# Selective state-space layer with residual, then routed mixture-of-experts feed-forward

A Trainium2 kernel in raw Bass, and a series of changes to it. Each change is traced through the code, then its result is given.

The kernel walks the sequence in 52 segments of up to 10 steps, six to a window, and keeps the states of three segments in the ring `h`, where each state row has 11 columns. For a segment Pool writes the input products into `h`, DVE scans them with the decay factors held in PSUM, and `restart` puts the scaled last column into the next slot. The scanned states are then multiplied in place by C: DVE takes states 0 to CP0 - 1 from the banks that `spread_c` fills, and Pool takes the rest from `cc4` in `c_last`. PE adds the products over the states in `sum_y`, DVE gates the result, and later parts project, normalise, route and run the experts. Counting semaphores such as `gscan`, `cm_done`, `cp_done` and `y_done` order the engines.

## The inputs

The reference program's inputs, by name, type and shape:

~~~text
L0_attn_x: float32 [8, 512, 128]
L0_attn_norm_w: float32 [128]
L0_attn_W_in: float32 [512, 128]
L0_attn_conv_w: float32 [256, 1, 4]
L0_attn_conv_b: float32 [256]
L0_attn_W_dt: float32 [256, 256]
L0_attn_b_dt: float32 [256]
L0_attn_W_B: float32 [16, 256]
L0_attn_W_C: float32 [16, 256]
L0_attn_A_log: float32 [256, 16]
L0_attn_D_param: float32 [256]
L0_attn_W_out: float32 [128, 256]
L0_attn_residual_scale: float32 []
L0_ffn_Wg: float32 [128, 16]
L0_ffn_w1: float32 [16, 128, 512]
L0_ffn_w2: float32 [16, 512, 128]
~~~

## The kernel

This version passes the check below. Parts that the changes do not touch are left out, as marked.

~~~python
from contextlib import ExitStack
import concourse.bass as bass
from concourse import mybir
ALU = mybir.AluOpType
ACT = mybir.ActivationFunctionType
AX_X = mybir.AxisListType.X
F32 = mybir.dt.float32
BF16 = mybir.dt.bfloat16
I32 = mybir.dt.int32
P = 128
SEG = 10
SLOT = SEG + 1
SPW = 6
HALF = 3
WIN = SPW * SEG
COLS = WIN + 1
TAPS = 4
GRID = WIN + TAPS
RING = 3
LNK = 6
EPS_LN, EPS_RMS = 1e-5, 1e-6
NO_TOKEN = 65536.0
MAX_NORM = 20.0
E_MAX = 2.0 ** 57
def at_least(eng, sem, n):
    if isinstance(n, int) and n <= 0:
        return
    eng.wait_ge(sem, n)
def mamba_moe(nc, x, norm_w, W_in, conv_w, conv_b, W_dt, b_dt, W_B, W_C, A_log, D_param, W_out,
              residual_scale, Wg, w1, w2, out):
    B, T, DM = x.shape
    DI, NST = A_log.shape
    E, _, F = w1.shape
    H = DI // P
    RH = NST * B
    ROWS = H * RH
    NSEG = (T + SEG - 1) // SEG
    NWIN = (NSEG + SPW - 1) // SPW
    TILES = B * GRID // P
    TOK = B * T
    NT = TOK // P
    CAP = (TOK + E - 1) // E
    FC = F // P
    CT = CAP // P
    assert DM == P and TILES * P == 512 and CAP == 256 and NWIN == 9 and B * SEG * H == 160
    BS = B * SEG
    GRAN = [(0, 82), (82, 128), (128, 210), (210, ROWS)]
    NG = len(GRAN)
    SQROW = 208
    CP0 = 12
    CGRP = [(0, 6), (6, 12)]
    NP = NST - CP0
    with ExitStack() as ctx:
        def sb(name, shape, dt=F32):
            return ctx.enter_context(nc.sbuf_tensor(name, shape, dt))
        def sem(name):
            return ctx.enter_context(nc.semaphore(name))
        def dram(name, shape):
            return nc.dram_tensor(name, shape, F32, kind="Internal").ap()
        xpad = dram("xpad", (TOK + GRID, DM))
        b_d = dram("b_d", (NWIN, SPW, NST, BS))
        c_d = dram("c_d", (NWIN, SPW, NP, BS))
        cdg_d = dram("cdg_d", (2, SPW, CP0, CP0, BS))
        b0_d = dram("b0_d", (NST, B))
        xx_d = dram("xx_d", (NWIN, P, TILES * DM))
        rows_d = dram("rows_d", (TOK, 2 * DM))
# ... lines 67 to 95 left out
        h = sb("h", [P, RING, ROWS * SLOT])
        scr = sb("scr", [P, RING * (NST + NP) * BS])
        bb = scr[:, 0:RING * NST * BS].rearrange("p (r c) -> p r c", r=RING)
        cc4 = scr[:, RING * NST * BS:].rearrange("p (r c) -> p r c", r=RING)
        sqb = sb("sqb", [P, ROWS])
        b0s = sb("b0s", [P, B])
# ... lines 102 to 121 left out
        u = sb("u", [P, 2, H, B * COLS])
        bsb = sb("bsb", [P, SPW, B, SEG])
        b0b = sb("b0b", [P, NST, B])
        cs = sb("cs", [NST, SPW * BS])
        cdg = sb("cdg", [P, 2, CP0 * BS])
        yg = sb("yg", [P, 2, H, B, GRID])
        h2b = sb("h2b", [P, TILES, DM])
        h2T = sb("h2T", [P, TILES, P])
        lgb = sb("lgb", [P, TILES, E])
        ps = ctx.enter_context(nc.psum_tensor("ps", [P, 8, 512], F32))
        CBANK = (3, 4)
        YB, PA, PB = 5, 6, 7
        FCOL = H * BS
        NCOL = FCOL + B
        LCOL = NCOL + H * NST
        def cols(t, hf):
            return t[:, hf, :].rearrange("p (b c) -> p b c", b=B)
        def rows(t, r):
            return t[:, r, :].rearrange("p (r c) -> p r c", c=SLOT)
        def bank(k):
            return ps[:, k, :]
        def bankc(k):
            return ps[:, k, 0:B * COLS]
        def region(G):
            if G % 2:
                return ps[:, 2, :]
            return ps[:, 0:2, :].rearrange("p k c -> p (k c)")
# ... lines 149 to 154 left out
        ld_cc = [sem(f"ld_cc{r}") for r in range(RING)]
        ld_cd = [sem(f"ld_cd{r}") for r in range(2)]; st_cz = sem("st_cz"); st_cd = sem("st_cd")
        st_pad = sem("st_pad"); st_b = sem("st_b"); st_c = sem("st_c"); st_b0 = sem("st_b0"); st_xx = sem("st_xx")
        st_x1 = sem("st_x1"); st_lg = sem("st_lg")
        const_pool = sem("const_pool"); const_dve = sem("const_dve"); asc_s = sem("asc_s")
        taps_ready = sem("taps_ready"); wtr_done = sem("wtr_done"); w_ready = sem("w_ready")
        rs_s = sem("rs_s"); da_zero = sem("da_zero")
        ln_stat = sem("ln_stat"); ln_small = sem("ln_small"); xx_made = sem("xx_made"); xn_ready = sem("xn_ready")
        xT_done = sem("xT_done"); xnT_ready = sem("xnT_ready")
        xh_done = sem("xh_done"); g_done = sem("g_done"); x_read = sem("x_read"); tg_done = sem("tg_done")
        xc_ready = sem("xc_ready"); sg_made = sem("sg_made")
        dt_done = sem("dt_done"); bc_done = sem("bc_done"); dt_read = sem("dt_read"); e_capped = sem("e_capped")
        ln_step = sem("ln_step"); dt_step = sem("dt_step")
        cs_ready = sem("cs_ready"); bsb_ready = sem("bsb_ready"); b0_ready = sem("b0_ready")
        u_done = sem("u_done")
        tanh_done = sem("tanh_done")
        exp_done = sem("exp_done"); bm_done = sem("bm_done"); gscan = sem("gscan")
        sq_done = sem("sq_done"); nrm_done = sem("nrm_done")
        s8_ready = sem("s8_ready"); fac_done = sem("fac_done")
        pow_done = sem("pow_done"); nrt_done = sem("nrt_done"); rec_done = sem("rec_done")
        h0_ready = sem("h0_ready"); cb_done = sem("cb_done"); cm_done = sem("cm_done"); cp_done = sem("cp_done"); cp_step = sem("cp_step")
        y_done = sem("y_done"); yg_done = sem("yg_done"); pre_done = sem("pre_done")
        op_done = sem("op_done"); x1_done = sem("x1_done"); st2_done = sem("st2_done")
        rstd2_done = sem("rstd2_done"); h2_ready = sem("h2_ready"); h2T_done = sem("h2T_done")
        h2T_ready = sem("h2T_ready"); lg_done = sem("lg_done"); lg_ready = sem("lg_ready")
        stat_step = sem("stat_step"); stat2_step = sem("stat2_step")
        N_WLOAD = 11
        LAST_SEGS = NSEG - SPW * (NWIN - 1)
        LS = NSEG - 1
        LAST_STEPS = T - SEG * LS
        assert LAST_STEPS == 2
        last_done = sem("last_done")
        def steps(S):
            return LAST_STEPS if S == LS else SEG
        def ybank(S):
            return 2 if S == LS else YB
        def residual(o):
            return (xx, xnb) if o == NWIN - 1 else (xxr, h2b)
        def place_of(S):
            return S // SPW, S % SPW
        dAf = scr[:]
        hf_ = h[:].rearrange("p r c -> p (r c)")
        NS = E * CT
        def take(area, start, *shape):
            n = 1
            for d in shape:
                n *= d
            flat = area[:, start:start + n]
            names = "abcd"[:len(shape)]
            pat = " ".join(names)
            sizes = {c: d for c, d in zip(names, shape)}
            return (flat if len(shape) == 1 else flat.rearrange(f"p ({pat}) -> p {pat}", **sizes)), start + n
        WR = 4
        o = 0
# ... lines 209 to 221 left out
        AHEAD = 6
# ... lines 223 to 256 left out
        PRE, SLOTS, GATES = 0, 6, 7
# ... lines 258 to 269 left out
        LOCH = 4
# ... lines 271 to 273 left out
            def weights(e, k):
                sp.dma_start(w1s[:, k, :], w1[bass.ds(e, 1)].rearrange("o m f -> (o m) f")).then_inc(ld_we[k], 16)
                sp.dma_start(w2s[:, k], w2[bass.ds(e, 1)].rearrange("o (c p) m -> (o p) c m", p=P)).then_inc(ld_we[k], 16)
# ... lines 277 to 284 left out
        def pool_tail(pool):
# ... lines 286 to 293 left out
            def scatter(e):
                for t in range(CT):
                    i = CT * e + t
                    pool.indirect_dma_start(outr, bass.IndirectOffsetOnAxis(ap=sidx[:, i:i + 1], axis=0),
                                            fin[:, e % WR, t, :], None,
                                            bounds_check=TOK - 1, oob_is_err=False).then_inc(scattered[e % WR], 16)
            pool.wait_ge(hi_ready, 1)
            pool.tensor_tensor(idw[:, :, 1, :], ohhi, place.unsqueeze(2).to_broadcast([P, NT, NS]), ALU.mult).then_inc(places_in, 1)
            pool.wait_ge(st_x1, 96 * NWIN)
            pool.wait_ge(idx_ready, 1)
# ... lines 304 to 314 left out
            def turn_in(e, q):
                act.wait_ge(xeT_done, e + 1)
                at_least(act, up_done, 2 * (e - 1))
                act.copy(xTs[:, q, :], ps[:, q, 0:CAP]).then_inc(xeT_ready, 1)
            def relu(e, q):
                act.wait_ge(up_done, 2 * e + 1)
                at_least(act, down_done, e - 1)
                act.activation(hTs[:, q, 0:2].rearrange("p c s -> p (c s)"), ps[:, 2 + 2 * q, :],
                               ACT.Relu).then_inc(relu_a, 1)
            def keep_xx(e, k):
                at_least(act, fin_made, e - WR + 1)
                act.copy(xxe[:, k], xs[:, k, :, DM:2 * DM]).then_inc(xxe_ready, 1)
# ... lines 327 to 343 left out
        def dve_tail(dve):
# ... lines 345 to 347 left out
            def step(ins):
                n[0] += 1
                ins.then_inc(rt, 1)
                dve.wait_ge(rt, n[0])
# ... lines 352 to 360 left out
            step(dve.tensor_reduce(mx, v3(lga), AX_X, ALU.max))
            dve.tensor_tensor(v3(em), v3(lga), mx.unsqueeze(2).to_broadcast([P, NT, E]), ALU.subtract).then_inc(em_ready, 1)
            dve.wait_ge(em_ready, 1)
            step(dve.scalar_tensor_tensor(out=v3(cand), in0=v3(em), scalar=0.0, in1=iom.unsqueeze(1).to_broadcast([P, NT, E]),
# ... lines 365 to 370 left out
            dve.wait_ge(pre_mm, 1)
            dve.tensor_scalar(totp, ps[:, PRE, 0:E], -1.0, None, ALU.add).then_inc(pre_read, 1)
            dve.wait_ge(pre_read, 1)
            step(dve.tensor_tensor(e3(cand), e3(cum), totp.unsqueeze(2).to_broadcast([P, E, NT]), ALU.add))
# ... lines 375 to 379 left out
            dve.tensor_tensor(ohhi, iot.unsqueeze(1).to_broadcast([P, NT, NS]),
                              tile_no.unsqueeze(2).to_broadcast([P, NT, NS]), ALU.is_equal).then_inc(hi_ready, 1)
            dve.wait_ge(hi_ready, 1)
            dve.tensor_scalar(idw[:, :, 0, :], ohhi, part1, None, ALU.mult).then_inc(hi_ready, 1)
# ... lines 384 to 386 left out
            step(dve.tensor_reduce(held, ps[:, SLOTS, 0:2 * NS].rearrange("p (f c) -> p c f", c=NS), AX_X, ALU.add))
            dve.tensor_scalar(gidx[:], held, float(-NT), 0.0, ALU.add, ALU.max).then_inc(idx_ready, 1)
            dve.wait_ge(ex_done, 1)
            step(dve.tensor_reduce(se, v3(ex), AX_X, ALU.add))
# ... lines 391 to 398 left out
            dve.scalar_tensor_tensor(out=sidx[:], in0=held, scalar=float(-NT), in1=empty,
                                     op0=ALU.add, op1=ALU.add).then_inc(idx_ready, 1)
            def relu(e, q):
                dve.wait_ge(up_done, 2 * e + 2)
                at_least(dve, down_done, e - 1)
                dve.tensor_scalar(hTs[:, q, 2:4].rearrange("p c s -> p (c s)"), ps[:, 3 + 2 * q, :], 0.0, None,
                                  ALU.max).then_inc(relu_b, 1)
# ... lines 406 to 416 left out
            dve.tensor_reduce(gs, ps[:, GATES, 0:3 * NS].rearrange("p (f c) -> p c f", c=NS), AX_X,
                              ALU.add).then_inc(gs_ready, 1)
            dve.wait_ge(gs_ready, 1)
            take_out(0, 0, 0)
# ... lines 421 to 447 left out
            def gates():
                pe.wait_ge(gtw_done, 3)
                for k in range(NT):
                    ins = pe.matmul(ps[:, GATES, 0:3 * NS], ohlo[:, k, :], gtw[:, k].rearrange("p f c -> p (f c)"),
                                    start=(k == 0), stop=(k == NT - 1))
                ins.then_inc(gates_done, 1)
            def turn(e, k, loads):
                pe.wait_ge(gathered[k], 16 * CT * loads)
                at_least(pe, xeT_ready, e - 1)
                for t in range(CT):
                    ins = pe.transpose(ps[:, k % 2, t * P:(t + 1) * P], xs[:, k, t, 0:DM], ident[:])
                ins.then_inc(xeT_done, 1)
# ... lines 460 to 507 left out
        def _(sp):
# ... lines 509 to 511 left out
            def load_x_direct(t0, n, j0):
                for q in range(2):
                    sp.dma_start(xt[q * GRID + j0:q * GRID + j0 + n, :, :], xq[q, t0:t0 + n]).then_inc(ld_x, 16)
# ... lines 515 to 520 left out
            sp.dma_start(bdt[:], b_dt.rearrange("(k p) -> p k", p=P), allow_slow_non_contiguous=True).then_inc(ld_w, 16)
            sp.dma_start(dpar[:], D_param.rearrange("(k p) -> p k", p=P), allow_slow_non_contiguous=True).then_inc(ld_w, 16)
            sp.dma_start(asc[:], A_log.rearrange("(k p) n -> p k n", p=P)).then_inc(ld_w, 16)
            sp.dma_start(nw[:], norm_w.rearrange("(p o) -> p o", o=1)).then_inc(ld_w, 16)
            sp.dma_start(rs[:], residual_scale.unsqueeze(0).to_broadcast([P, 1])).then_inc(ld_w, 16)
            sp.dma_start(wg_s[:], Wg).then_inc(ld_w, 16)
            sp.wait_ge(const_dve, 5)
            sp.dma_start(z[0:NST, 14 * P:16 * P], W_C).then_inc(ld_bc, 16)
            sp.dma_start(z[32:32 + NST, 14 * P:16 * P], W_B).then_inc(ld_bc, 16)
            sp.dma_start(xpad[0:TOK, :].rearrange("(r k) m -> r (k m)", r=P),
                         x.rearrange("b (r k) m -> (b r) (k m)", r=P // B)).then_inc(st_pad, 16)
            sp.wait_ge(const_dve, 6)
            sp.dma_start(xpad[TOK:TOK + GRID, :],
                         yg[0:GRID, 0, 0, 0:DM // GRID, :].rearrange("p b t -> p (b t)")).then_inc(st_pad, 16)
            sp.wait_ge(const_dve, 7)
            sp.dma_start(cdg_d.rearrange("q s k n c -> (q s k n c)").rearrange("(p c) -> p c", p=P),
                         cdg[:].rearrange("p q c -> p (q c)")[:, 0:2 * SPW * CP0 * CP0 * BS // P]).then_inc(st_cz, 16)
            def store_xx(v):
                sp.wait_ge(xx_made, v + 1)
                sp.dma_start(xx_d[v], xx[:].rearrange("p i m -> p (i m)")).then_inc(st_xx, 16)
            def store_bc(v):
                sp.wait_ge(bsb_ready, v + 1)
                sp.dma_start(b_d[v].rearrange("s n c -> n s c"),
                             bsb[32:32 + NST].rearrange("p s b t -> p s (b t)")).then_inc(st_b, 16)
                sp.wait_ge(cs_ready, v + 1)
                sp.dma_start(c_d[v].rearrange("s n c -> n s c"),
                             cs[CP0:NST, :].rearrange("p (s c) -> p s c", c=BS)).then_inc(st_c, 16)
                at_least(sp, cb_done, 2 * SPW * (v - 1))
                if v == 0:
                    sp.wait_ge(st_cz, 16)
                d = cdg_d[v % 2]
                d = bass.AP(tensor=d.tensor, offset=d.offset,
                            ap=[[(CP0 + 1) * BS, CP0], [CP0 * CP0 * BS, SPW], [1, BS]])
                sp.dma_start(d, cs[0:CP0, :].rearrange("p (s c) -> p s c", c=BS)).then_inc(st_cd, 16)
            def spread_b(S):
                w, s = place_of(S)
                at_least(sp, bm_done, 4 * (S - RING + 1))
                sp.wait_ge(st_b, 16 * (w + 1))
                sp.dma_start(bb[:, S % RING, :], b_d[w, s].rearrange("(o n) c -> o (n c)", o=1)
                             .to_broadcast([P, NST * BS])).then_inc(ld_bb[S % RING], 16)
            def load_cd(S):
                w, s = place_of(S)
                at_least(sp, cb_done, 2 * (S - 1))
                sp.wait_ge(st_cd, 16 * (w + 1))
                sp.dma_start(cdg[0:CP0, S % 2, :],
                             cdg_d[w % 2, s].rearrange("k n c -> k (n c)")).then_inc(ld_cd[S % 2], 16)
            def spread_cp(S):
                w, s = place_of(S)
                at_least(sp, cp_done, S - RING + 1)
                sp.wait_ge(st_c, 16 * (w + 1))
                sp.dma_start(cc4[:, S % RING, :], c_d[w, s].rearrange("(o n) c -> o (n c)", o=1)
                             .to_broadcast([P, NP * BS])).then_inc(ld_cc[S % RING], 16)
            def load_x(v):
                sp.wait_ge(xx_made, v)
# ... lines 575 to 580 left out
            def load_xx(o):
                at_least(sp, st_x1, 96 * o)
                sp.wait_ge(st_xx, 16 * (o + 1))
                sp.dma_start(xxr[:].rearrange("p i m -> p (i m)"), xx_d[o]).then_inc(ld_xx, 16)
# ... lines 585 to 593 left out
            def store_lg(o, n):
                sp.wait_ge(lg_ready, o + 1)
                for q in range(2):
                    d = lg_d[bass.ds(WIN * o + q * T, (TILES - 1) * 2 * T + n), :]
                    d = bass.AP(tensor=d.tensor, offset=d.offset,
                                ap=[[E, n], [2 * T * E, TILES], [1, E]])
                    sp.dma_start(d, lgb[q * GRID + 3:q * GRID + 3 + n, :, :]).then_inc(st_lg, 16)
# ... lines 601 to 606 left out
            sp.dma_start(b0b[:].rearrange("p n b -> p (n b)"),
                         b0_d.rearrange("(o n) b -> o (n b)", o=1).to_broadcast([P, NST * B])).then_inc(ld_b0, 16)
            store_bc(0)
            spread_b(0)
# ... lines 611 to 616 left out
            for S in range(NSEG):
# ... lines 618 to 631 left out
                if s == 3 and w + 3 < NWIN:
                    load_x(w + 3)
                if s == (3 if w == NWIN - 1 else 4) and w >= 1:
                    store_out(w - 1, WIN)
            store_lg(NWIN - 2, WIN)
# ... lines 637 to 642 left out
        def _(pool):
# ... lines 644 to 648 left out
            def ln_pool(v, part):
# ... lines 650 to 654 left out
                def step(ins):
                    n[0] += 1
                    ins.then_inc(ln_small, 1)
                    pool.wait_ge(ln_small, LNK * v + n[0])
                if part == 0:
                    step(pool.tensor_tensor(lnp[:, 6:8, :], mv[:, :, 1].unsqueeze(1).to_broadcast([P, 2, TILES]),
                                            eps2[:], ALU.add))
                    step(pool.tensor_tensor(lnp[:, 0, :], lnp[:, 6, :], neghalf_e[:], ALU.pow))
                elif part == 1:
                    step(pool.tensor_tensor(lnp[:, 1, :], lnp[:, 7, :], neghalf_e[:], ALU.pow))
                    step(pool.tensor_tensor(nmean, mv[:, :, 0], minus4[:], ALU.mult))
                else:
                    step(pool.tensor_tensor(lnp[:, 2:4, :], nmean.unsqueeze(1).to_broadcast([P, 2, TILES]),
                                            lnp[:, 0:2, :], ALU.mult))
                    step(pool.tensor_tensor(a1, lnp[:, 0, :], ones4[:], ALU.add))
            def make_u(v, hf):
                pool.wait_ge(dt_step, 2 * (v + 1))
                pool.wait_ge(xc_ready, 2 * v + hf + 1)
                at_least(pool, bm_done, 4 * SPW * (v - 1))
                pool.tensor_tensor(u[:, v % 2, hf, :], dtb[:, v % 2, hf, :], xc[:, v % 3, hf, :],
                                   ALU.mult).then_inc(u_done, 1)
            def products(S, halves=range(H)):
# ... lines 677 to 679 left out
                at_least(pool, y_done, S - RING + 1)
                at_least(pool, h0_ready, S - RING + 2)
                hr = rows(h, S % RING)
                nn = NST // 2
                for hf in halves:
                    us = cols(u[:, w % 2], hf)[:, :, SEG * s + 1:SEG * s + 1 + SEG]
                    for n0 in (0, nn):
                        o = hr[:, hf * RH + n0 * B:hf * RH + (n0 + nn) * B, 1:SLOT]
                        pool.tensor_tensor(
                            o.rearrange("p (n b) t -> p n b t", b=B),
                            us.unsqueeze(1).to_broadcast([P, nn, B, SEG]),
                            bb[:, S % RING, n0 * BS:(n0 + nn) * BS].rearrange("p (n b t) -> p n b t", b=B, t=SEG),
                            ALU.mult).then_inc(bm_done, 1)
            def c_last(S):
                pool.wait_ge(ld_cc[S % RING], 16 * (S // RING + 1))
                pool.wait_ge(gscan, NG * (S + 1))
                if S == LS:
                    pool.wait_ge(last_done, 1)
                n = steps(S)
                m = rows(h, S % RING).rearrange("p (f r) t -> p f r t", f=H)[:, :, CP0 * B:NST * B, 0:n]
                pool.tensor_tensor(m, m, cc4[:, S % RING, :].rearrange("p (r t) -> p r t", t=SEG)[:, :, 0:n]
                                   .unsqueeze(1).to_broadcast([P, H, NP * B, n]), ALU.mult).then_inc(cp_step, 1)
                pool.wait_ge(cp_step, S + 1)
                a, b = m[:, :, 0:2 * B, :], m[:, :, 2 * B:4 * B, :]
                pool.tensor_tensor(a, a, b, ALU.add).then_inc(cp_done, 1)
            def root(k):
                pool.wait_ge(s8_ready, k + 1)
                pool.tensor_tensor(nrm8[:], s8[:], half_e[:], ALU.pow).then_inc(pow_done, 1)
                pool.wait_ge(pow_done, k + 1)
                pool.tensor_tensor(nrt8[:], nrm8[:], guard8[:], ALU.add).then_inc(nrt_done, 1)
            def out_pool(o):
                pool.wait_ge(st2_done, o + 1)
                pool.tensor_tensor(ve2[:], mv2[:, :, 1], eps_ln, ALU.add).then_inc(rstd2_done, 1)
                pool.tensor_tensor(nmean2[:], mv2[:, :, 0], minus4[:], ALU.mult).then_inc(rstd2_done, 1)
                pool.wait_ge(rstd2_done, 4 * o + 1)
                pool.tensor_tensor(rstd2[:], ve2[:], neghalf_e[:], ALU.pow).then_inc(rstd2_done, 1)
                pool.wait_ge(rstd2_done, 4 * o + 3)
                pool.tensor_tensor(nbias2[:], nmean2[:], rstd2[:], ALU.mult).then_inc(rstd2_done, 1)
            pool.wait_ge(const_dve, 6)
            for part in range(3):
# ... lines 720 to 732 left out
            for hf in range(H):
                pool.tensor_tensor(sqb[:, hf * RH:(hf + 1) * RH].rearrange("p (n b) -> p n b", b=B),
                                   cols(u[:, 0], hf)[:, :, 0].unsqueeze(1).to_broadcast([P, NST, B]),
                                   b0b[:], ALU.mult).then_inc(pre_done, 1)
            root(0)
# ... lines 738 to 768 left out
        def _(act):
# ... lines 770 to 778 left out
            def evac_xT(v):
                act.wait_ge(xT_done, v + 1)
                at_least(act, g_done, 2 * v)
                act.copy(xnT[:].rearrange("p b t -> p (b t)"), bank(PA)).then_inc(xnT_ready, 1)
            def decay(G):
                S, g = G // NG, G % NG
                w, s = place_of(S)
                if g == 0:
                    act.wait_ge(tanh_done, 2 * w + (1 if s < HALF else 2))
                at_least(act, gscan, G - 1)
                r0, r1 = GRAN[g]
# ... lines 790 to 800 left out
            def norm_x(v):
                act.wait_ge(ln_small, LNK * (v + 1))
                at_least(act, xT_done, v)
                for i in range(TILES):
                    ins = act.activation(xnb[:, i, :], xt[:, i, :], ACT.Identity, scale=lnp[:, 1, i:i + 1],
                                         bias=lnp[:, 3, i:i + 1])
                ins.then_inc(xn_ready, 1)
            def add_norm(v):
                at_least(act, st_xx, 16 * v)
                for i in range(TILES):
                    ins = act.activation(xx[:, i, :], xt[:, i, :], ACT.Identity, scale=lnp[:, 4, i:i + 1],
                                         bias=lnp[:, 2, i:i + 1])
                ins.then_inc(xx_made, 1)
# ... lines 814 to 821 left out
            def tanh_gate(v, hf):
                act.wait_ge(g_done, 2 * v + hf + 1)
                if hf == 0:
                    at_least(act, yg_done, SPW * (v - 1))
                act.activation(sgn[:, v % 2, hf, :], bankc((PA, PB)[hf]), ACT.Tanh).then_inc(tg_done, 1)
            def exp_dt(v, hf):
                at_least(act, u_done, H * (v - 1))
                act.wait_ge(dt_done, 2 * v + hf + 1)
                act.activation(dtb[:, v % 2, hf, :], bankc((PA, PB)[hf]), ACT.Exp,
                               bias=bdt[:, hf:hf + 1]).then_inc(dt_read, 1)
# ... lines 832 to 845 left out
            def log_dt(v):
                act.wait_ge(e_capped, v + 1)
                act.activation(dtb[:, v % 2], dtb[:, v % 2], ACT.Ln, bias=1.0).then_inc(ln_step, 1)
            def clamp_dt(v):
                act.wait_ge(ln_step, v + 1)
                act.activation(dtb[:, v % 2], dtb[:, v % 2], ACT.Tanh, scale=0.5 / 0.0495,
                               bias=spb[:, 0:1]).then_inc(dt_step, 1)
            def scale_dt(v):
                act.wait_ge(dt_step, 2 * v + 1)
                act.activation(dtb[:, v % 2], dtb[:, v % 2], ACT.Copy, scale=0.0495 / 0.5, bias=0.0505).then_inc(dt_step, 1)
                act.wait_ge(dt_step, 2 * (v + 1))
# ... lines 857 to 868 left out
            def evac_h2T(o):
                act.wait_ge(h2T_done, o + 1)
                at_least(act, lg_done, o)
                act.copy(h2T[:].rearrange("p i m -> p (i m)"), bank(PB)).then_inc(h2T_ready, 1)
# ... lines 873 to 990 left out
        def _(dve):
# ... lines 992 to 1006 left out
            dve.memset(ones_w[:], 1.0)
            dve.memset(cdg[:], 0.0).then_inc(const_dve, 1)
            def ln_stats(v, src, b6, m2, ready, count, step, done):
                dve.wait_ge(ready, count)
# ... lines 1011 to 1018 left out
            def ln_in(v):
                ln_stats(v, xt, bst, mv, ld_x, 32 * (v + 1), stat_step, ln_stat)
# ... lines 1021 to 1032 left out
            def make_xc(v, hf):
                dve.wait_ge(x_read, 2 * v + hf + 1)
                dve.scalar_tensor_tensor(out=xc[:, v % 3, hf, :], in0=thx[:, hf, :], scalar=1.0,
                                         in1=xc[:, v % 3, hf, :], op0=ALU.add, op1=ALU.mult).then_inc(xc_ready, 1)
            def cap_e(v):
                dve.wait_ge(dt_read, 2 * (v + 1))
                dve.tensor_scalar(dtb[:, v % 2], dtb[:, v % 2], E_MAX, None, ALU.min).then_inc(e_capped, 1)
            def make_gate(v, hf):
                dve.wait_ge(tg_done, 2 * v + hf + 1)
                dve.scalar_tensor_tensor(out=sgn[:, v % 2, hf, :], in0=sgn[:, v % 2, hf, :], scalar=1.0,
                                         in1=bankc((PA, PB)[hf]), op0=ALU.add, op1=ALU.mult).then_inc(sg_made, 1)
            def take_norm(k):
                dve.wait_ge(nrm_done, k + 1)
                dve.tensor_reduce(s8[:], ps[0:B, YB, NCOL:NCOL + H * NST], AX_X, ALU.add).then_inc(s8_ready, 1)
            def factor(k):
                dve.wait_ge(nrt_done, k + 1)
                dve.reciprocal(fac8[:], nrt8[:]).then_inc(rec_done, 1)
            def restart(k, last):
                dve.wait_ge(fac_done, k + 1)
                at_least(dve, y_done, k - RING + 1)
                dve.scalar_tensor_tensor(
                    out=rows(h, k % RING)[:, :, 0].rearrange("p (r b) -> p r b", b=B),
                    in0=ps[:, YB, FCOL:FCOL + B].unsqueeze(1).to_broadcast([P, H * NST, B]), scalar=1.0,
                    in1=last.rearrange("p (r b) -> p r b", b=B), op0=ALU.min, op1=ALU.mult).then_inc(h0_ready, 1)
            def gate_y(S):
                w, s = place_of(S)
                dve.wait_ge(y_done, S + 1)
                dve.wait_ge(sg_made, 2 * (w + 1))
                if s == 0:
                    at_least(dve, op_done, w - 1)
                n = steps(S)
                dve.tensor_tensor(
                    yg[:, w % 2].rearrange("p h b t -> p (h b) t")[:, :, 3 + SEG * s:3 + SEG * s + n],
                    ps[:, ybank(S), 0:H * B * n].rearrange("p (r t) -> p r t", t=n),
                    sgn[:, w % 2].rearrange("p h (b c) -> p (h b) c", c=COLS)[:, :, SEG * s:SEG * s + n],
                    ALU.mult).then_inc(yg_done, 1)
            def scan(S, g):
                G = NG * S + g
                dve.wait_ge(exp_done, G + 1)
                dve.wait_ge(bm_done, 4 * S + (2, 2, 4, 4)[g])
                if g == 0:
                    dve.wait_ge(h0_ready, S + 1)
                r0, r1 = GRAN[g]
                hs = h[:, S % RING, r0 * SLOT:r1 * SLOT]
                dve.tensor_tensor_scan(hs, region(G)[:, 0:(r1 - r0) * SLOT], hs, 0.0, ALU.mult, ALU.add).then_inc(gscan, 1)
            def last_step():
                dve.wait_ge(h0_ready, LS + 1)
                dve.wait_ge(nrm_done, LS + 1)
                hr = rows(h, LS % RING)
                for g in range(NG):
                    G = NG * LS + g
                    r0, r1 = GRAN[g]
                    dve.wait_ge(exp_done, G + 1)
                    dve.tensor_tensor(sqb[:, r0:r1], hr[:, r0:r1, 0],
                                      region(G)[:, 0:(r1 - r0) * SLOT].rearrange("p (r c) -> p r c", c=SLOT)[:, :, 1],
                                      ALU.mult).then_inc(gscan, 1)
                dve.wait_ge(gscan, NG * NSEG)
                dve.wait_ge(bm_done, 4 * NSEG)
                dve.tensor_tensor(hr[:, :, 1], hr[:, :, 1], sqb[:], ALU.add).then_inc(last_done, 1)
            def c_mult(S, j, n0, n1):
                dve.wait_ge(cb_done, 2 * S + j + 1)
                if S == LS:
                    dve.wait_ge(last_done, 1)
                else:
                    dve.wait_ge(gscan, NG * (S + 1))
                bk, c0, n = CBANK[j], (n0 - CGRP[j][0]) * BS, steps(S)
                m = rows(h, S % RING).rearrange("p (f r) t -> p f r t", f=H)[:, :, n0 * B:n1 * B, 0:n]
                dve.tensor_tensor(m, m, ps[:, bk, c0:c0 + (n1 - n0) * BS].rearrange("p (r t) -> p r t", t=SEG)[:, :, 0:n]
                                  .unsqueeze(1).to_broadcast([P, H, (n1 - n0) * B, n]),
                                  ALU.mult).then_inc(cm_done, (n1 - n0) // 3)
            def add_out(o):
                dve.wait_ge(op_done, o + 1)
                res = residual(o)[0]
                if res is xxr:
                    dve.wait_ge(ld_xx, 16 * (o + 1))
                else:
                    dve.wait_ge(xx_made, NWIN)
                dve.scalar_tensor_tensor(out=res[:].rearrange("p i m -> p (i m)"), in0=bank(PA), scalar=rs[:, 0:1],
                                         in1=res[:].rearrange("p i m -> p (i m)"), op0=ALU.mult,
                                         op1=ALU.add).then_inc(x1_done, 1)
            def out_stats(o):
                ln_stats(o, residual(o)[0], bst2, mv2, x1_done, o + 1, stat2_step, st2_done)
            def evac_lg(o):
                dve.wait_ge(lg_done, o + 1)
                at_least(dve, st_lg, 32 * o)
                bk, c0 = (YB, LCOL) if o < NWIN - 2 else (PB, 0)
                dve.tensor_copy(lgb[:].rearrange("p i e -> p (i e)"), ps[:, bk, c0:c0 + TILES * E]).then_inc(lg_ready, 1)
            ln_in(0)
# ... lines 1121 to 1133 left out
            dve.wait_ge(rs_s, 1)
            dve.tensor_scalar(rs[:], rs[:], 0.25, 0.25, ALU.mult, ALU.add).then_inc(rs_s, 1)
            dve.wait_ge(const_pool, 2)
            for hf in range(H):
# ... lines 1138 to 1152 left out
            dve.wait_ge(pre_done, 3)
            h_first = rows(h, 2)[:, :, 1]
            dve.tensor_tensor(sqb[:].rearrange("p (b r) -> p r b", b=B), h_first.rearrange("p (r b) -> p r b", b=B),
                              h_first.rearrange("p (r b) -> p r b", b=B), ALU.mult).then_inc(sq_done, 1)
            take_norm(0)
            factor(0)
            restart(0, h_first)
            for S in range(NSEG):
                w, s = place_of(S)
                v1, v2, o = w + 1, w + 2, w - 1
                prep, out_ = v1 < NWIN, o >= 0
                last = S + 1 == NSEG
                if last:
                    last_step()
                    c_mult(S, 0, 0, 6)
                    c_mult(S, 1, 6, 12)
                    gate_y(S - 1)
                    continue
                scan(S, 0)
                if s == 3 and 0 <= o < NWIN - 2:
                    out_stats(o)
                scan(S, 1)
                if s == 0 and w == 0:
                    make_xc(v1, 0)
                scan(S, 2)
                if s == 3 and prep:
                    make_gate(v1, 0)
                scan(S, 3)
                if S > 0:
                    gate_y(S - 1)
                if s == 5 and out_:
                    evac_lg(o)
                c_mult(S, 0, 0, 3)
                take_norm(S + 1)
                c_mult(S, 0, 3, 6)
                n0 = 6
                if s == 0 and prep:
                    make_xc(v1, 1)
# ... lines 1191 to 1193 left out
                    cap_e(v1)
                elif s == 2 and out_:
                    add_out(o)
                    if w == NWIN - 1:
                        out_stats(o)
                elif s == 3 and prep:
                    make_gate(v1, 1)
                elif s == 4 and w + 3 < NWIN:
                    ln_in(w + 3)
                elif s == 5 and v2 < NWIN:
                    make_xc(v2, 0)
                else:
                    c_mult(S, 1, 6, 9)
                    n0 = 9
                factor(S + 1)
                c_mult(S, 1, n0, 12)
                restart(S + 1, rows(h, S % RING)[:, :, SEG])
            gate_y(LS)
            add_out(NWIN - 1)
            out_stats(NWIN - 1)
            evac_lg(NWIN - 2)
            evac_lg(NWIN - 1)
            dve_tail(dve)
        @block.tensor
        def _(pe):
            pe.wait_ge(const_pool, 2)
            pe.wait_ge(taps_ready, 1)
            pe.wait_ge(ld_w, 16 * N_WLOAD)
            pe.wait_ge(ld_bc, 32)
            for g in range(5):
                for k in range(4 * g, min(4 * g + 4, 18)):
                    ins = pe.transpose(ps[:, g, (k % 4) * P:(k % 4 + 1) * P], nat[:, k, :], ident[:])
                ins.then_inc(wtr_done, 1)
            def turn_x(v):
                pe.wait_ge(xn_ready, v + 1)
                if v > 0:
                    pe.wait_ge(sg_made, 2 * (v - 1) + 1)
                for i in range(TILES):
                    ins = pe.transpose(ps[:, PA, i * P:(i + 1) * P], xnb[:, i, :], ident[:])
                ins.then_inc(xT_done, 1)
            def project_x(v, hf, k0=0, k1=TAPS):
                if k0 == 0:
                    if hf == 0:
                        pe.wait_ge(xnT_ready, v + 1)
                    else:
                        at_least(pe, sg_made, 2 * v)
                        at_least(pe, h2T_ready, v - 2)
# ... lines 1241 to 1245 left out
            def project_gate(v, hf):
                if hf == 0:
                    at_least(pe, x1_done, v - 1)
                    pe.wait_ge(dt_read, 2 * v + 1)
                else:
                    pe.wait_ge(cs_ready, v + 1)
                    pe.wait_ge(bsb_ready, v + 1)
# ... lines 1253 to 1256 left out
            def project_dt(v, hf, ih):
                pe.wait_ge(xc_ready, 2 * v + ih + 1)
                pe.wait_ge(x_read, 2 * v + hf + 1)
                ins = pe.matmul(bankc((PA, PB)[hf]), wT[:, 10 + hf * H + ih, :], xc[:, v % 3, ih, :],
                                start=(ih == 0), stop=(ih == H - 1))
                if ih == H - 1:
                    ins.then_inc(dt_done, 1)
            def project_bc(v, ih):
                pe.wait_ge(dt_read, 2 * (v + 1))
                ins = pe.matmul(bankc(PB), wT[:, 14 + ih, :], xc[:, v % 3, ih, :], start=(ih == 0), stop=(ih == H - 1))
                if ih == H - 1:
                    ins.then_inc(bc_done, 1)
            def project_out(o):
                if o == NWIN - 1:
                    pe.wait_ge(yg_done, NSEG)
                    pe.wait_ge(x1_done, o)
                else:
                    pe.wait_ge(yg_done, SPW * (o + 1))
                    if o + 2 < NWIN:
                        pe.wait_ge(dt_read, 2 * (o + 2) + 1)
                    else:
                        pe.wait_ge(sg_made, 2 * (o + 1) + 1)
                for i in range(TILES):
# ... lines 1280 to 1284 left out
            def turn_h2(o):
                pe.wait_ge(h2_ready, o + 1)
                if o + 2 < NWIN:
                    pe.wait_ge(sg_made, 2 * (o + 3))
                else:
                    pe.wait_ge(sg_made, 2 * NWIN)
                    pe.wait_ge(lg_ready, o)
# ... lines 1292 to 1294 left out
            def route(o, S):
                pe.wait_ge(h2T_ready, o + 1)
                bk, c0 = PB, 0
                if o < NWIN - 2:
                    bk, c0 = YB, LCOL
                    pe.wait_ge(h0_ready, S + 1)
                    pe.wait_ge(yg_done, S - 1)
                for i in range(TILES):
# ... lines 1303 to 1314 left out
            def norm_spread(k):
                pe.wait_ge(rec_done, k + 1)
                pe.matmul(ps[:, YB, FCOL:FCOL + B], fac8[:, 0:1].to_broadcast([B, P]), ident[0:B, 0:B],
                          start=True, stop=True).then_inc(fac_done, 1)
            def spread_c(S, j):
                if j == 0:
                    pe.wait_ge(ld_cd[S % 2], 16 * (S // 2 + 1))
                at_least(pe, cm_done, 4 * S + (-2, 0)[j])
                n0, n1 = CGRP[j]
                pe.matmul(ps[:, CBANK[j], 0:(n1 - n0) * BS], ones_w[:], cdg[:, S % 2, n0 * BS:n1 * BS],
                          start=True, stop=True).then_inc(cb_done, 1)
            def keep_clock(bk=PA):
                pe.matmul(bank(bk), ones_w[:], wT[:, 0:4, :].rearrange("p k c -> p (k c)"), start=True, stop=True)
            def sum_states(S, n0, n1):
                hr = rows(h, S % RING).rearrange("p (f r) t -> p f r t", f=H)
                for n in range(n0, n1):
                    pe.matmul(ps[:, ybank(S), 0:H * B * steps(S)], ident[:], hr[:, :, n * B:(n + 1) * B, 0:steps(S)],
                              start=(n == 0), stop=False)
            def sum_y(S):
                w, s = place_of(S)
                pe.wait_ge(cm_done, 4 * S + 4)
                if S < LS:
                    pe.wait_ge(h0_ready, S + 2)
                    at_least(pe, yg_done, S)
                n = steps(S)
                sum_states(S, 0, CP0)
                pe.wait_ge(cp_done, S + 1)
                sum_states(S, CP0, CP0 + 2)
                for hf in range(H):
                    ins = pe.matmul(ps[:, ybank(S), hf * B * n:(hf + 1) * B * n], diag_d[:, hf, :],
                                    xc[:, w % 3, hf, :].rearrange("p (b c) -> p b c", c=COLS)[:, :, SEG * s:SEG * s + n],
                                    start=False, stop=(hf == H - 1))
                ins.then_inc(y_done, 1)
            turn_x(0)
            pe.wait_ge(w_ready, 2)
            pe.wait_ge(const_dve, 7)
            pe.wait_ge(asc_s, 4)
            for hf in range(H):
                project_x(0, hf)
            for hf in range(H):
                project_dt(0, hf, 0)
                project_dt(0, hf, 1)
            project_bc(0, 0)
# ... lines 1358 to 1430 left out
_INS = ['L0_attn_x', 'L0_attn_norm_w', 'L0_attn_W_in', 'L0_attn_conv_w', 'L0_attn_conv_b', 'L0_attn_W_dt',
        'L0_attn_b_dt', 'L0_attn_W_B', 'L0_attn_W_C', 'L0_attn_A_log', 'L0_attn_D_param', 'L0_attn_W_out',
        'L0_attn_residual_scale', 'L0_ffn_Wg', 'L0_ffn_w1', 'L0_ffn_w2']
def kernel(**inputs):
# ... lines 1435 to 1440 left out
    for name in _INS:
# ... lines 1442 to 1445 left out
        args.append(nc.dram_tensor(f"in_{name}_dram", a.shape, _mybir.dt.from_np(a.dtype), kind="ExternalInput").ap())
    shape = inputs['L0_attn_x'].shape
    args.append(nc.dram_tensor("out_0_dram", shape, _mybir.dt.float32, kind="ExternalOutput").ap())
# ... lines 1449 to 1452 left out
~~~

## The check

Each version is built for the chip and then run in the instruction-level simulator with its race detector on. The run must end, and the outputs must be finite and agree with the reference within bounds. A version can fail by a data race (a PSUM bank conflict among them), a semaphore race, a deadlock, NaN or inf, wrong values, a read of memory that it has not written, or a refusal by the build. The simulator fills memory that was never written with NaN and refuses most reads of bytes that still belong to an earlier tile.

## Change 1, to the kernel above

~~~diff
--- before.py
+++ after.py
@@ -533,8 +533,8 @@
             sp.dma_start(xpad[TOK:TOK + GRID, :],
                          yg[0:GRID, 0, 0, 0:DM // GRID, :].rearrange("p b t -> p (b t)")).then_inc(st_pad, 16)
             sp.wait_ge(const_dve, 7)
-            sp.dma_start(cdg_d.rearrange("q s k n c -> (q s k n c)").rearrange("(p c) -> p c", p=P),
-                         cdg[:].rearrange("p q c -> p (q c)")[:, 0:2 * SPW * CP0 * CP0 * BS // P]).then_inc(st_cz, 16)
+            sp.dma_start(cdg_d.rearrange("q s k n c -> (q s k n c)").rearrange("(p c) -> p c", p=12 * B),
+                         cdg[0:12 * B].rearrange("p q c -> p (q c)")[:, 0:SPW * CP0 * CP0 * BS // (6 * B)]).then_inc(st_cz, 16)
             def store_xx(v):
                 sp.wait_ge(xx_made, v + 1)
                 sp.dma_start(xx_d[v], xx[:].rearrange("p i m -> p (i m)")).then_inc(st_xx, 16)
@@ -698,10 +698,7 @@
                 n = steps(S)
                 m = rows(h, S % RING).rearrange("p (f r) t -> p f r t", f=H)[:, :, CP0 * B:NST * B, 0:n]
                 pool.tensor_tensor(m, m, cc4[:, S % RING, :].rearrange("p (r t) -> p r t", t=SEG)[:, :, 0:n]
-                                   .unsqueeze(1).to_broadcast([P, H, NP * B, n]), ALU.mult).then_inc(cp_step, 1)
-                pool.wait_ge(cp_step, S + 1)
-                a, b = m[:, :, 0:2 * B, :], m[:, :, 2 * B:4 * B, :]
-                pool.tensor_tensor(a, a, b, ALU.add).then_inc(cp_done, 1)
+                                   .unsqueeze(1).to_broadcast([P, H, NP * B, n]), ALU.mult).then_inc(cp_done, 1)
             def root(k):
                 pool.wait_ge(s8_ready, k + 1)
                 pool.tensor_tensor(nrm8[:], s8[:], half_e[:], ALU.pow).then_inc(pow_done, 1)
@@ -1165,7 +1162,7 @@
                 if last:
                     last_step()
                     c_mult(S, 0, 0, 6)
-                    c_mult(S, 1, 6, 12)
+                    c_mult(S, 1, 6, CP0)
                     gate_y(S - 1)
                     continue
                 scan(S, 0)
@@ -1339,7 +1336,7 @@
                 n = steps(S)
                 sum_states(S, 0, CP0)
                 pe.wait_ge(cp_done, S + 1)
-                sum_states(S, CP0, CP0 + 2)
+                sum_states(S, CP0, NST)
                 for hf in range(H):
                     ins = pe.matmul(ps[:, ybank(S), hf * B * n:(hf + 1) * B * n], diag_d[:, hf, :],
                                     xc[:, w % 3, hf, :].rearrange("p (b c) -> p b c", c=COLS)[:, :, SEG * s:SEG * s + n],
~~~

The change drops c_last's pairwise add, has sum_y sum all states up to NST, zero-fills cdg_d from 12 * B partitions of cdg, and writes one bound as CP0. Two things are to be checked: whether the new zero-fill covers cdg_d exactly from zeroed columns inside cdg, and whether cp_done, now raised by the multiply, covers every state that sum_states reads.

`cdg_d` holds 2 * 6 * 12 * 12 * 80 = 138240 elements. The destination is cut into 12 * B = 96 runs, and the source takes 6 * 12 * 12 * 80 // 48 = 1440 columns of 96 partitions; 96 * 1440 = 138240. A partition of `cdg` has 2 * 960 = 1920 columns, and the single `dve.memset(cdg[:], 0.0)` zeroes all of them; `sp.wait_ge(const_dve, 7)` still precedes the store. `load_cd` first overwrites `cdg` after `st_cd`, whose first store waits for `st_cz`, so the source stays zero while it is read.

The multiply in `c_last` covers rows 96 to 127 of each half, states 12 to 15, and raises `cp_done` once per segment on its own completion. `pe.wait_ge(cp_done, S + 1)` stands before the matmuls for those four states, and each now holds its own product only. With states 0 to 11 behind `cm_done`, all 16 enter once. The bound CP0 is still 12, so DVE and Pool keep disjoint rows. `spread_cp` refills `cc4` behind the same count, after the multiply has read it.

Verdict: it passes the check.

Result: the version passed the check.

## Change 2, on top of change 1

~~~diff
--- before.py
+++ after.py
@@ -47,8 +47,8 @@
     GRAN = [(0, 82), (82, 128), (128, 210), (210, ROWS)]
     NG = len(GRAN)
     SQROW = 208
-    CP0 = 12
-    CGRP = [(0, 6), (6, 12)]
+    CP0 = 11
+    CGRP = [(0, 6), (6, CP0)]
     NP = NST - CP0
     with ExitStack() as ctx:
         def sb(name, shape, dt=F32):
@@ -172,7 +172,7 @@
         sq_done = sem("sq_done"); nrm_done = sem("nrm_done")
         s8_ready = sem("s8_ready"); fac_done = sem("fac_done")
         pow_done = sem("pow_done"); nrt_done = sem("nrt_done"); rec_done = sem("rec_done")
-        h0_ready = sem("h0_ready"); cb_done = sem("cb_done"); cm_done = sem("cm_done"); cp_done = sem("cp_done"); cp_step = sem("cp_step")
+        h0_ready = sem("h0_ready"); cb_done = sem("cb_done"); cm_done = sem("cm_done"); cp_done = sem("cp_done")
         y_done = sem("y_done"); yg_done = sem("yg_done"); pre_done = sem("pre_done")
         op_done = sem("op_done"); x1_done = sem("x1_done"); st2_done = sem("st2_done")
         rstd2_done = sem("rstd2_done"); h2_ready = sem("h2_ready"); h2T_done = sem("h2T_done")
@@ -1096,7 +1096,7 @@
                 m = rows(h, S % RING).rearrange("p (f r) t -> p f r t", f=H)[:, :, n0 * B:n1 * B, 0:n]
                 dve.tensor_tensor(m, m, ps[:, bk, c0:c0 + (n1 - n0) * BS].rearrange("p (r t) -> p r t", t=SEG)[:, :, 0:n]
                                   .unsqueeze(1).to_broadcast([P, H, (n1 - n0) * B, n]),
-                                  ALU.mult).then_inc(cm_done, (n1 - n0) // 3)
+                                  ALU.mult).then_inc(cm_done, 2 if n1 - n0 > 3 else 1)
             def add_out(o):
                 dve.wait_ge(op_done, o + 1)
                 res = residual(o)[0]
@@ -1203,7 +1203,7 @@
                     c_mult(S, 1, 6, 9)
                     n0 = 9
                 factor(S + 1)
-                c_mult(S, 1, n0, 12)
+                c_mult(S, 1, n0, CP0)
                 restart(S + 1, rows(h, S % RING)[:, :, SEG])
             gate_y(LS)
             add_out(NWIN - 1)
~~~

The change lowers CP0 to 11, moving one state from the DVE path to Pool, and adjusts CGRP, the c_mult bound and cm_done increment, and removes cp_step. Two things are to be checked: whether cm_done still rises by four per segment under every split of c_mult calls, and whether cdg_d, cdg and scr, which are sized by CP0 and NP, stay consistent with their accesses.

A segment's first group comes as (0, 3) and (3, 6), one increment each. The second comes as (6, 9) and (9, 11), widths 3 and 2, one each, or as (6, 11), width 5, which gives 2. The last segment makes (0, 6) and (6, 11), 2 each. Every split gives four, the first two from group 0, so `4 * S - 2`, `4 * S` and `4 * S + 4` keep their meaning.

`cdg_d` now has 2 * 6 * 11 * 11 * 80 = 116160 elements, and the zero store moves 96 * 1210 = 116160 from partitions of `cdg` that are 1760 columns wide. `load_cd` fills 11 partitions of 880 columns, the width of one `cdg` slot. `spread_c` writes 5 * 80 = 400 columns for group 1, and `c_mult` reads up to column 400.

`scr` is 3 * (16 + 5) * 80 = 5040 columns; `bb` takes 3840 and `cc4` three slots of 400. `c_last` multiplies 40 rows of 10 from such a slot, rows 88 to 127, and DVE stops at row 87. `c_last` raises `cp_done` alone, so it does not need `cp_step`.

Verdict: it passes the check.

Result: the version passed the check.

## Change 3, on top of change 2

~~~diff
--- before.py
+++ after.py
@@ -1162,7 +1162,7 @@
                 if last:
                     last_step()
                     c_mult(S, 0, 0, 6)
-                    c_mult(S, 1, 6, CP0)
+                    c_mult(S, 1, 6, 12)
                     gate_y(S - 1)
                     continue
                 scan(S, 0)
~~~

The change sets the upper state bound of the last segment's second c_mult call to 12, while CP0 stays 11. Two things are to be checked: whether every column of CBANK[1] that this call reads was written by spread_c for that segment, and whether each state of h is multiplied by only one of c_mult and c_last, with no unordered access between them.

`CGRP` is [(0, 6), (6, 11)], so `spread_c(S, 1)` writes columns 0 to 399 of `CBANK[1]`. The call with bounds 6 and 12 views 480 columns and takes the factor for state 11 from columns 400 to 479, outside what `spread_c` wrote for the segment. That alone is a fault.

In `h` the call reads and writes rows 48 to 95 of each half, columns 0 to 1. `c_last` for this segment reads and writes rows 88 to 127, the same columns. Rows 88 to 95, state 11, belong to both. `c_mult` waits on `cb_done` and `last_done`; `c_last` waits on `ld_cc`, `gscan` and `last_done`. The one increment of `last_done` releases both engines.

No earlier DVE wait can cover this Pool write, since it starts only after `last_done`. PE cannot relay it either: `sum_y` first needs `cm_done` at `4 * S + 4`, which includes this call. Two in-place updates of state 11 are therefore unordered. The data race is met at the access, before the bad factor could show in an output.

Verdict: it fails with a data race.

Result: the version failed with a data race.

~~~text
RaceCondition: Single-core race (core 0)
READ(h) without proper synchronization with prior op WRITE(h) which is Pool instruction #481, but this READ is only synchronized with Pool instructions through #475.
Prior Instruction I-2069 :  PL TensorTensor wait:S[last_done]>=1 out=[dt.float32@h_set+968:[[8448, 128], [1408, 2], [11, 40], [1, 2]]] in=[dt.float32@h_set+968:[[8448, 128], [1408, 2], [11, 40], [1, 2]], dt.float32@scr_set+3840:[[5040, 128], [0, 2], [10, 40], [1, 2]]] op=AluOpType.mult  update:S[cp_done]++1
Current Instruction I-6406 : DVE TensorTensor out=[dt.float32@h_set+528:[[8448, 128], [1408, 2], [11, 48], [1, 2]]] in=[dt.float32@h_set+528:[[8448, 128], [1408, 2], [11, 48], [1, 2]], dt.float32@ps_set+2048:[[4096, 128], [0, 2], [10, 48], [1, 2]]] op=AluOpType.mult  update:S[cm_done]+=2
~~~

## Change 4, on top of change 2

~~~diff
--- before.py
+++ after.py
@@ -1336,7 +1336,7 @@
                 n = steps(S)
                 sum_states(S, 0, CP0)
                 pe.wait_ge(cp_done, S + 1)
-                sum_states(S, CP0, NST)
+                sum_states(S, CP0, CP0 + 2)
                 for hf in range(H):
                     ins = pe.matmul(ps[:, ybank(S), hf * B * n:(hf + 1) * B * n], diag_d[:, hf, :],
                                     xc[:, w % 3, hf, :].rearrange("p (b c) -> p b c", c=COLS)[:, :, SEG * s:SEG * s + n],
~~~

The change makes sum_y add only states CP0 and CP0 + 1 after its cp_done wait, where it added every state up to NST. Two things are to be checked: whether the products of all NST states still reach ybank(S) given what c_last writes, and whether y_done still marks the end of every use of that h slot before products refills it.

In the version it starts from CP0 is 11, and `c_last` performs one multiply over rows 88 to 127 of each half. It leaves five separate products, states 11 to 15, each in its own rows; nothing in `c_last` folds one state into another. `sum_states(S, 0, CP0)` adds states 0 to 10, and `sum_states(S, CP0, CP0 + 2)` adds n = 11 and 12. That makes 13 matmuls for 16 states. The products of states 13, 14 and 15 stay in `h` and never reach `ybank(S)`, in both halves and in all 52 segments. The matmuls with `diag_d` then add only the D term.

`y_done` sits on the last of those matmuls. PE matmuls complete in program order, as the Trainium skill's "TensorE: Matmul & The Clock Gate" states, so it marks the end of every read of the slot by `sum_y`. `pe.wait_ge(cp_done, S + 1)` came earlier and covers the whole Pool multiply, the unread states included. The refill by `products` behind `y_done` is ordered. The sum that `gate_y` reads lacks three states, so the output values are wrong.

Verdict: it gives wrong values.

Result: the version gave wrong values.

~~~text
output 0 (8, 512, 128): relative error 5.094e-01 (under 2e-2 is asked for); farthest at (0, 395, 89): -25.052946090698242 for 17.252531051635742
~~~

## Change 5, to the kernel above

~~~diff
--- before.py
+++ after.py
@@ -533,8 +533,8 @@
             sp.dma_start(xpad[TOK:TOK + GRID, :],
                          yg[0:GRID, 0, 0, 0:DM // GRID, :].rearrange("p b t -> p (b t)")).then_inc(st_pad, 16)
             sp.wait_ge(const_dve, 7)
-            sp.dma_start(cdg_d.rearrange("q s k n c -> (q s k n c)").rearrange("(p c) -> p c", p=P),
-                         cdg[:].rearrange("p q c -> p (q c)")[:, 0:2 * SPW * CP0 * CP0 * BS // P]).then_inc(st_cz, 16)
+            sp.dma_start(cdg_d.rearrange("q s k n c -> (q s k n c)").rearrange("(p c) -> p c", p=12 * B),
+                         cdg[0:12 * B].rearrange("p q c -> p (q c)")[:, 0:SPW * CP0 * CP0 * BS // (6 * B)]).then_inc(st_cz, 16)
             def store_xx(v):
                 sp.wait_ge(xx_made, v + 1)
                 sp.dma_start(xx_d[v], xx[:].rearrange("p i m -> p (i m)")).then_inc(st_xx, 16)
~~~

The change issues the initial zero store to cdg_d from 12 * B partitions of cdg, with a longer run per partition, instead of from all P partitions. Two things are to be checked: whether partitions times run length equals the element count of cdg_d exactly, and whether each source run lies inside the part of cdg that the memset behind const_dve has zeroed.

`cdg_d` has shape (2, SPW, CP0, CP0, BS), that is 2 * 6 * 12 * 12 * 80 = 138240 elements. With B = 8 the destination is cut into 12 * B = 96 equal runs of 1440. The source takes partitions 0 to 95 and columns up to 6 * 12 * 12 * 80 // (6 * 8) = 69120 // 48 = 1440. Both sides are 96 by 1440, and 96 * 1440 = 138240, so every element of the flat destination is written once.

A partition of `cdg` holds 2 * 12 * 80 = 1920 columns, so a run of 1440 stays inside it, crossing from the first slot of 960 into the second. One instruction, `dve.memset(cdg[:], 0.0).then_inc(const_dve, 1)`, zeroes the whole tensor; a wait that covered 1080 columns per partition covers 1440 as well, and `sp.wait_ge(const_dve, 7)` is unchanged.

The store still raises `st_cz` by 16, and `store_bc(0)` waits for 16 before it puts the diagonal into `cdg_d`. `load_cd` writes `cdg` only after `st_cd`, hence after this read has ended.

Verdict: it passes the check.

Result: the version passed the check.
